# A change to a kernel

A Trainium2 kernel in raw Bass. Each change is traced through the code before it is run; then its result is given, and at the end why.

## The inputs

The reference program's inputs, by name, type and shape:

~~~text
x: float32 [6250, 128]
src: int32 [100000]
dst: int32 [100000]
edge_attr_128: float32 [100000, 128]
L0_gnn_W1: float32 [256, 128]
L0_gnn_b1: float32 [128]
L0_gnn_W2: float32 [128, 128]
L0_gnn_b2: float32 [128]
L0_gnn_W3: float32 [128, 128]
L0_gnn_b3: float32 [128]
L0_gnn_ln_w: float32 [128]
L0_gnn_ln_b: float32 [128]
L1_gnn_Wq: float32 [2, 128, 128]
L1_gnn_bq: float32 [2, 128]
L1_gnn_Wk: float32 [2, 128, 128]
L1_gnn_bk: float32 [2, 128]
L1_gnn_Wv: float32 [2, 128, 128]
L1_gnn_bv: float32 [2, 128]
L1_gnn_Wo: float32 [2, 128, 128]
L1_gnn_bo: float32 [2, 128]
L1_gnn_Wpos: float32 [2, 128, 128]
L1_gnn_bpos: float32 [2, 128]
L1_gnn_Wdeg: float32 [2, 1, 128]
L1_gnn_bdeg: float32 [2, 128]
L1_gnn_ln1_g: float32 [2, 128]
L1_gnn_ln1_b: float32 [2, 128]
L1_gnn_ln2_g: float32 [2, 128]
L1_gnn_ln2_b: float32 [2, 128]
L1_gnn_W1: float32 [2, 128, 512]
L1_gnn_b1: float32 [2, 512]
L1_gnn_W2: float32 [2, 512, 128]
L1_gnn_b2: float32 [2, 128]
~~~

## The kernel

This version passes the check below. Parts that the changes do not touch are left out, as marked.

~~~python
from contextlib import ExitStack
import concourse.bass as bass
from concourse import mybir
ALU = mybir.AluOpType
ACT = mybir.ActivationFunctionType
AX_X = mybir.AxisListType.X
F32 = mybir.dt.float32
BF16 = mybir.dt.bfloat16
I32 = mybir.dt.int32
ENGINE = mybir.EngineType
P = 128
N, E, D = 6250, 100000, 128
# ... lines 13 to 17 left out
NT = -(-N // P)
NPAD = NT * P
LAST_ROWS = N - (NT - 1) * P
CLAMPED = "the step tables are clamped to this range where they are built"
SHIFT = 7
AT_EDGES = 128
AT_TILES = -(-E // AT_EDGES)
QUAD, QUADS = 4, 8
BODY = QUAD * QUADS
AT_BODIES = -(-(AT_TILES + NT - 1) // BODY)
AT_STEPS = AT_BODIES * BODY
AT_QUADS = AT_BODIES * QUADS
KV_SLOTS = BODY // 2
ARENA = 14400
ES_SUB = 4
# ... lines 33 to 43 stand in the diff
assert GROUP * GROUPS == NT and P * SUBS[0][1] <= 512
class Table:
    def __init__(self, no, name, edges, tiles, steps, src):
        self.no, self.name, self.edges, self.tiles = no, name, edges, tiles
        self.chunks = -(-tiles // P)
        self.step_chunks = -(-steps // P)
        self.rows, self.steps = self.chunks * P, self.step_chunks * P
        self.last_start = E - edges
        self.repeated = tiles * edges - E
        self.src = src
# ... lines 54 to 60 stand in the diff
    with ctx:
        ctx.enter_context(nc.allow_non_contiguous_dma(reason="columns of indices and of small parameters"))
        def sb(name, shape, dt=F32):
            return ctx.enter_context(nc.sbuf_tensor(name, shape, dt))
        def sem(name):
            return ctx.enter_context(nc.semaphore(name))
        def sems(name, n):
            return [sem(f"{name}{i}") for i in range(n)]
# ... lines 69 to 74 left out
            T.nt_dram = dram(f"{T.name}_node_tile", [T.steps], I32)
        es_start_dram = dram("es_first_edge", [ES.steps], I32)
        xcur = sb("x_stream", [P, NT, D])
        q_all = sb("queries", [P, NT, D])
# ... lines 79 to 88 stand in the diff
        at_src = sb("at_src", [P, AT.steps], I32)
        es_dst = sb("es_dst", [P, ES.steps, ES_SUB])
        es_start = sb("es_start", [1, ES.steps], I32)
        es_nt = sb("es_nt", [1, ES.steps], I32)
        at_nt = sb("at_nt", [1, AT.steps], I32)
        idx_stage = sb("idx_stage", [P, 2, KV_SLOTS], I32)
        w1_0 = sb("w1_0", [P, 2, D])
        w2_0 = sb("w2_0", [P, D])
        w3_0 = sb("w3_0", [P, D])
        cols_0 = sb("cols_0", [P, 2])
        rows_0 = sb("rows_0", [P, 3, D])
        w_qkv = [sb(f"w_qkv{l}", [P, 3 * D]) for l in range(LAYERS)]
        wdeg_bc = [sb(f"wdeg_bc{l}", [P, 3 * D]) for l in range(LAYERS)]
        bqkv_bc = [sb(f"bqkv_bc{l}", [P, 3 * D]) for l in range(LAYERS)]
        w_o = [sb(f"w_o{l}", [P, D]) for l in range(LAYERS)]
        w_up = [sb(f"w_up{l}", [P, FF]) for l in range(LAYERS)]
        w_down = [sb(f"w_down{l}", [P, FF // P, D]) for l in range(LAYERS)]
        b_up = [sb(f"b_up{l}", [P, FF // P]) for l in range(LAYERS)]
        rows_l = [sb(f"rows_l{l}", [P, 2, D]) for l in range(LAYERS)]
        bn = sb("bn", [P, GROUP, 6])
        norm_stat = sb("norm_stat", [P, 5, GROUP])
        mean, gap, spread2, var_eps, rstd = (norm_stat[:, i, :] for i in range(5))
        att_s = [sb(f"att_self{u}", [P, 3, 4 * HEADS]) for u in range(2)]
        arena = sb("arena", [P, ARENA])
        bank = ctx.enter_context(nc.psum_tensor("bank", [P, 8, 512], F32))
# ... lines 114 to 116 left out
            def take(self, words):
                while self.at + words > self.regions[0].shape[1]:
                    self.regions.pop(0)
                    self.at = 0
                v = self.regions[0][:, self.at:self.at + words]
                self.at += words
                return v
        area = Area(arena[:, :], xcur[:, :, :].rearrange("p t d -> p (t d)"), q_all[:, :, :].rearrange("p t d -> p (t d)"))
        for T in TABLES:
            T.first = area.take(T.chunks).bitcast(I32)
# ... lines 127 to 139 left out
            T.rel = area.take(T.step_chunks * T.edges).rearrange("p (k e) -> p k e", e=T.edges)
        src_f = area.take(AT.steps).rearrange("p (k e) -> p k e", e=P)
        iota_s = area.take(AT.steps)
# ... lines 143 to 151 stand in the diff
        ones_b = area.take(P // 2).bitcast(BF16)
        src_i = area.take(2 * HIST_PAD)[0:HIST_ROWS, :].bitcast(I32).rearrange("p (a c) -> p a c", a=2)
        raw_qkv = [area.take(3 * D) for _ in range(LAYERS)]
        raw_pos = [area.take(D) for _ in range(LAYERS)]
        pos_t = [area.take(D) for _ in range(LAYERS)]
        raw_a = [area.take(3 * D) for _ in range(LAYERS)]
        bqkv_row = [area.take(3 * D)[0:1, :] for _ in range(LAYERS)]
# ... lines 159 to 168 stand in the diff
        dist = area.take(QUAD * P).rearrange("p (j n) -> p j n", j=QUAD)
        sel_t = area.take(2 * QUAD * P).rearrange("p (k j e) -> p k j e", k=2, j=QUAD)
        q_win = area.take(2 * QUAD * D).rearrange("p (k j d) -> p k j d", k=2, j=QUAD)
# ... lines 172 to 174 left out
        area = Area(arena[:, :])
# ... lines 176 to 204 left out
        s_rel = sem("rel_ready")
        s_relt = sem("rel_transposed")
        s_tab = sem("table_ready")
        s_nt_out = {T.name: sem(f"{T.name}_nt_written") for T in TABLES}
        s_nt_in = {T.name: sem(f"{T.name}_nt_loaded") for T in TABLES}
# ... lines 210 to 217 stand in the diff
        hist_mm = sem("hist_counted")
        s_degmm = sem("degree_summed")
        s_degdve = sem("degree_parts_ready")
# ... lines 221 to 224 left out
        n_ends = {"es": 0, "at": 0}
        n_rows = {"es": 0, "at": 0}
        W0_LOADS = 3 + 2 + 3
        WL_LOADS = LAYERS * (3 + 1 + 1 + 1 + 1 + 3 + 7 + 1 + 2)
        def sp_prepare(sp):
            sp.wait_ge(s_ends_zero, 1)
            for T in TABLES:
                e, full, tail = T.edges, (T.chunks - 1) * P, T.tiles - (T.chunks - 1) * P
                tiled = dst[0:(T.tiles - 1) * e].rearrange("(t e) -> t e", e=e)
                parts = []
                for c in range(T.chunks - 1):
                    parts += [(T.first[:, c:c + 1], tiled[c * P:(c + 1) * P, 0:1]),
                              (T.last[:, c:c + 1], tiled[c * P:(c + 1) * P, e - 1:e])]
                c = T.chunks - 1
                parts += [(T.first[0:tail - 1, c:c + 1], tiled[full:, 0:1]),
                          (T.last[0:tail - 1, c:c + 1], tiled[full:, e - 1:e]),
                          (T.first[tail - 1:tail, c:c + 1], column(dst[(T.tiles - 1) * e:(T.tiles - 1) * e + 1])),
                          (T.last[tail - 1:tail, c:c + 1], column(dst[E - 1:E]))]
# ... lines 243 to 246 left out
            for T in TABLES:
                e, last = T.edges, T.tiles - 1
                r = T.rows_dram
                parts = [(r[0:last, 0:e], dst[0:last * e].rearrange("(t e) -> t e", e=e)),
                         (r[last:last + 1, T.repeated:e], dst[last * e:E].rearrange("(o e) -> o e", o=1)),
                         (r[0:last, T.width - 1:T.width], dst[0:last * e].rearrange("(t e) -> t e", e=e)[:, 0:1]),
                         (r[last:last + 1, T.width - 1:T.width], column(dst[last * e:last * e + 1])),
                         (r[T.tiles:T.rows, T.width - 1:T.width], zero_i[0:T.rows - T.tiles, 0:1])]
# ... lines 255 to 257 left out
                for a in range(0, e, P):
                    parts.append((r[T.tiles:T.rows, a:a + P], neg1[0:T.rows - T.tiles, :]))
# ... lines 260 to 266 left out
        def sp_tables(sp):
            for T in TABLES:
                sp.wait_ge(s_rel, T.no + 1)
                sp.dma_start(T.nt_dram.rearrange("(k p) -> p k", p=P), T.nt_i).then_inc(s_nt_out[T.name], 16)
                n = 16
                if T is ES:
                    sp.dma_start(es_start_dram.rearrange("(k p) -> p k", p=P), T.start_i).then_inc(s_nt_out[T.name], 16)
                    n = 32
                sp.wait_ge(s_nt_out[T.name], n)
                sp.dma_start((es_nt if T is ES else at_nt)[:, :],
                             T.nt_dram.rearrange("(o s) -> o s", o=1)).then_inc(s_nt_in[T.name], 16)
                if T is ES:
                    sp.dma_start(es_start[:, :], es_start_dram.rearrange("(o s) -> o s", o=1)).then_inc(s_nt_in[T.name], 16)
        def act_load_weights(act):
            act.wait_ge(s_ends_zero, 1)
            act.dma_start(src_i[:, 0, 0:HIST_COLS], src.rearrange("(p c) -> p c", p=HIST_ROWS)).then_inc(s_src, 16)
# ... lines 283 to 289 left out
            for l in range(LAYERS):
# ... lines 291 to 296 left out
                cols = [w["ln1_g"], w["ln1_b"], w["bpos"], w["bdeg"], w["Wdeg"].rearrange("o d -> (o d)"), w["ln2_g"], w["ln2_b"]]
                loads += [(cols_l[l][:, i:i + 1], column(c)) for i, c in enumerate(cols)]
# ... lines 299 to 303 left out
        def pool_prepare(pool):
# ... lines 305 to 308 left out
            pool.memset(ones_f[:, :], 1.0)
            pool.memset(ident[:, :], 1.0)
            pool.memset(half_neg[:, :], -0.5).then_inc(s_const, 1)
            pool.iota(iota_i, [[1, AT.steps]], base=0, channel_multiplier=0)
            pool.iota(step_id_i, [[P, AT.step_chunks]], base=0, channel_multiplier=1)
            pool.iota(node_id_i, [[P, NT]], base=0, channel_multiplier=1).then_inc(s_iota, 1)
            pool.wait_ge(s_const, 1)
            pool.affine_select(out=tri, in_=tri, pattern=[[1, P]], compare_op=ALU.is_ge, fill=0.0, base=0, channel_multiplier=-1)
            pool.affine_select(out=ident[:, :], in_=ident[:, :], pattern=[[1, P]], compare_op=ALU.is_equal, fill=0.0, base=0,
                               channel_multiplier=-1).then_inc(s_identity, 1)
        def pool_gather_rows(pool):
            for T in TABLES:
                pool.wait_ge(s_rows[T.name], n_rows[T.name])
                pool.wait_ge(s_tile_i, T.no + 1)
                for k in range(T.step_chunks):
                    pool.indirect_dma_start(T.step_rows[:, k, :], None, T.rows_dram,
                                            bass.IndirectOffsetOnAxis(T.tile_i[:, k:k + 1], 0)).then_inc(s_got[T.name], 16)
        chain = [0]
        def link(dve, ins):
            chain[0] += 1
            ins.then_inc(s_dve, 1)
            dve.wait_ge(s_dve, chain[0])
        def dve_prepare(dve):
            for T in TABLES:
                dve.memset(T.first, 0)
# ... lines 334 to 337 left out
            link(dve, dve.memset(agg[:, :, :], 0.0))
            dve.wait_ge(s_iota, 1)
            dve.tensor_copy(iota_s, iota_i)
# ... lines 341 to 348 stand in the diff
                link(dve, dve.tensor_scalar(T.last, T.last, SHIFT, None, ALU.arith_shift_right))
                dve.scalar_tensor_tensor(out=T.ones_steps[:, :, 1], in0=T.last, scalar=1.0, in1=T.first, op0=ALU.add,
                                         op1=ALU.subtract).then_inc(s_steps, 1)
            dve.wait_ge(s_src, 16)
            dve.tensor_scalar(src_i[:, 1, :], src_i[:, 0, :], SHIFT, None, ALU.arith_shift_right)
            link(dve, dve.tensor_scalar(src_i[:, 0, :], src_i[:, 0, :], P - 1, None, ALU.bitwise_and))
            dve.tensor_copy(src_lo[:, :], src_i[:, 0, :])
            link(dve, dve.tensor_copy(src_hi[:, :], src_i[:, 1, :]))
            for T in TABLES:
                dve.wait_ge(s_incl, T.no + 1)
                link(dve, dve.tensor_copy(T.incl, small(T, 0)))
# ... lines 360 to 362 left out
            for T in TABLES:
# ... lines 364 to 366 left out
                if T is ES:
                    dve.tensor_scalar(T.start_i, sums[:, :, 0], float(T.edges), float(T.last_start), ALU.mult, ALU.min)
                dve.tensor_scalar(T.tile_i, sums[:, :, 0], float(T.rows - 1), None, ALU.min).then_inc(s_tile_i, 1)
            dve_weights(dve)
            for T in TABLES:
                dve.wait_ge(s_got[T.name], 16 * T.step_chunks)
                link(dve, dve.tensor_scalar(T.ftile_i, T.step_rows[:, :, T.width - 1], SHIFT, None, ALU.arith_shift_right))
                link(dve, dve.tensor_tensor(T.ftile, T.ftile_i, T.off, ALU.subtract))
                link(dve, dve.tensor_tensor(T.ftile, T.ftile, T.step_id, ALU.add))
                link(dve, dve.tensor_scalar(T.ftile, T.ftile, 0.0, float(NT - 1), ALU.max, ALU.min))
                dve.tensor_copy(T.nt_i, T.ftile)
                link(dve, dve.tensor_scalar(T.nt_nodes, T.ftile, float(P), None, ALU.mult))
                for k in range(T.step_chunks):
                    rel = T.nt_nodes[:, k:k + 1]
                    if T is ES:
                        last = dve.tensor_scalar(T.rel[:, k, :], T.step_rows[:, k, 0:T.edges], rel, None, ALU.subtract)
                    else:
                        last = dve.tensor_scalar(T.rel[:, k, :], T.step_rows[:, k, 0:T.edges], -1.0, rel, ALU.mult, ALU.add)
# ... lines 385 to 388 left out
            dve.tensor_copy(es_dst[:, :, :].rearrange("p (k s) j -> p k s j", s=P),
                            bank[:, 6:8, :].rearrange("p b (j s) -> p b s j", s=P)).then_inc(s_tab, 1)
            dve.wait_ge(s_relt, 2)
            dve.tensor_copy(at_negdst[:, :], bank[:, 2:4, :].rearrange("p b c -> p (b c)")[:, 0:AT.steps])
            dve.tensor_copy(at_src[:, :], bank[:, 4:6, :].rearrange("p b c -> p (b c)")[:, 0:AT.steps]).then_inc(s_tab, 1)
# ... lines 394 to 428 left out
        def pe_prepare(pe):
            pe.wait_ge(s_identity, 1)
            for T in TABLES:
                pe.wait_ge(s_steps, T.no + 1)
                last = pe.matmul(small(T, 0), tri, T.ones_steps[:, :, 1], start=True, stop=T.chunks == 1, skip_group_check=True)
                for c in range(T.chunks - 1):
                    last = pe.matmul(small(T, 0)[:, c + 1:], ones_b, T.ones_steps[:, c:c + 1, 1].to_broadcast([P, T.chunks - 1 - c]),
                                     start=False, stop=c == T.chunks - 2, skip_group_check=True)
# ... lines 437 to 455 left out
            for l in range(LAYERS):
# ... lines 457 to 459 left out
                pe.matmul(b, ones_f[0:1, :], bqkv_row[l], start=False, stop=False)
# ... lines 461 to 463 left out
            for k in range(ES.step_chunks):
                for j in range(ES_SUB):
                    last = pe.transpose(bank[:, 6 + k, j * P:(j + 1) * P],
                                        ES.rel[:, k, :].rearrange("s (p j) -> s p j", j=ES_SUB)[:, :, j], ident[:, :])
# ... lines 468 to 472 left out
            last.then_inc(s_relt, 1)
        def sp_edge_sums(sp):
            sp.wait_ge(s_nt_in["es"], 32)
# ... lines 476 to 553 stand in the diff
            dve.wait_ge(s_degpow, 2)
            link(dve, dve.tensor_scalar(stat[:, 5:6], stat[:, 5:6], 1e-6, None, ALU.add))
            link(dve, dve.reciprocal(stat[:, 6:7], stat[:, 5:6]))
            link(dve, dve.tensor_scalar(deg[:, :], deg[:, :], stat[:, 6:7], None, ALU.mult))
        def pool_degree(pool):
            pool.memset(stat[:, 4:5], 0.5).then_inc(s_degpow, 1)
            pool.wait_ge(s_degdve, 3)
            pool.wait_ge(s_degpow, 1)
            pool.tensor_tensor(stat[:, 5:6], stat[:, 3:4], stat[:, 4:5], ALU.pow).then_inc(s_degpow, 1)
# ... lines 563 to 578 left out
        def node_view(buf, g, u, lo=0, hi=D):
            base, t = tiles_at(g, u)
            return buf[:, bass.ds(base, t), lo:hi]
        def rows_of(d, g, u, whole):
            base, t = tiles_at(g, u)
            return d[bass.ds(base * P, whole * P), :].rearrange("(t p) c -> p t c", p=P)
        class Phase:
# ... lines 586 to 593 left out
            def wait_last(self, eng, name, u, n):
                if not (isinstance(n, int) and self.at(name, u, n) == 0):
                    eng.wait_ge(self.s(name, u), self.at(name, u, n))
# ... lines 597 to 613 left out
        def sp_dense(sp, F):
# ... lines 615 to 625 left out
            def body(g, last):
                for u in range(2):
                    if F.kind == MLP:
                        F.wait_last(sp, "x1", u, g)
                        transfer(x, xb[u], g, u, last, False, s("loaded", u))
                    if F.kind == FINAL:
                        F.wait_last(sp, "xob", u, g)
                        transfer(x1_dram, t1[u], g, u, last, False, s("loaded", u))
                for u in range(2):
                    if F.kind == MLP:
                        sp.wait_ge(s("x1", u), F.at("x1", u, g + 1))
                        transfer(x1_dram, xo[u], g, u, last, True, s("saved", u))
                    if F.pre is not None:
                        sp.wait_ge(s("biased", u), F.at("biased", u, g + 1))
                        base, t = tiles_at(g, u)
                        sp.dma_start(kv_dram[F.pre][bass.ds(base * P, t * P), :].rearrange("(t p) c -> p t c", p=P),
                                     qkv[u][:, 0:t, D:3 * D]).then_inc(s("kv_out", u), 16)
                    if F.kind == FINAL:
                        sp.wait_ge(s("y", u), F.at("y", u, g + 1))
                        transfer(out, xo[u], g, u, last, True, s("saved", u))
            return body
        def pool_rstd(pool, F, count):
            pool.wait_ge(F.s("var", 0), F.at("var", 0, count))
            pool.tensor_tensor(rstd, var_eps, half_neg[:, :], ALU.pow).then_inc(F.s("rstd", 0), 1)
        def pool_dense(pool, F):
            s, l = F.s, F.pre
            def body(g, last):
                if F.kind == MLP:
                    pool_rstd(pool, F, F.norms * g + 1)
                    for u in range(2):
# ... lines 656 to 658 left out
                        pool.tensor_copy(agg_s[u][:, 0:t, :], node_view(agg, g, u, 0, D)).then_inc(s("agg_s", u), 1)
                    for i in range(1, F.norms):
                        pool_rstd(pool, F, F.norms * g + i + 1)
                else:
                    lp = F.post
                    for u in range(2):
                        t = SUBS[u][1]
                        F.wait_last(pool, "xo", u, g)
                        pool.tensor_tensor(xb[u][:, 0:t, :], node_view(xcur, g, u),
                                           rows_l[lp][:, 0:1, :].to_broadcast([P, t, D]), ALU.add).then_inc(s("xb", u), 1)
                    pool_rstd(pool, F, F.norms * g + 1)
                    for u in range(2):
                        t = SUBS[u][1]
                        if F.kind == FINAL:
                            pool.wait_ge(s("loaded", u), F.at("loaded", u, 16 * (g + 1)))
                            pool.tensor_tensor(xob[u][:, 0:t, :], xo[u][:, 0:t, :], t1[u][:, 0:t, :], ALU.add).then_inc(s("zw", u), 1)
                            pool.wait_ge(s("zw", u), F.at("zw", u, g + 1))
                            pool.tensor_tensor(xob[u][:, 0:t, :], xob[u][:, 0:t, :],
                                               rows_l[lp][:, 1:2, :].to_broadcast([P, t, D]), ALU.add).then_inc(s("xob", u), 1)
                        else:
                            pool.tensor_tensor(xob[u][:, 0:t, :], xo[u][:, 0:t, :],
                                               rows_l[lp][:, 1:2, :].to_broadcast([P, t, D]), ALU.add).then_inc(s("xob", u), 1)
                    if F.pre is not None:
                        pool_rstd(pool, F, F.norms * g + 2)
                if F.pre is not None:
# ... lines 684 to 689 left out
                    for u in range(2):
                        t = SUBS[u][1]
                        pool.wait_ge(s("qkv_out", u), F.at("qkv_out", u, SUBS[u][1] * (g + 1)))
                        pool.tensor_tensor(qkv[u][:, 0:t, :], qkv[u][:, 0:t, :],
                                           bqkv_bc[l][:, :].unsqueeze(1).to_broadcast([P, t, 3 * D]), ALU.add).then_inc(s("biased", u), 1)
# ... lines 695 to 703 left out
        def pe_dense(pe, F):
            s = F.s
            def body(g, last):
# ... lines 707 to 772 left out
        def act_dense(act, F):
            s = F.s
            def move(u, wait, n, dest, done, func=ACT.Copy, bias=None, from_bank=None):
# ... lines 776 to 779 left out
            def body(g, last):
                if F.kind == MLP:
                    for u in range(2):
                        move(u, "t", 2 * g + 1, t_sb[u], "t_sb", ACT.Relu)
                    for u in range(2):
                        move(u, "aggt", g + 1, agg_t[u], "aggt_sb")
                    for u in range(2):
                        move(u, "h1", g + 1, h1_t[u], "h1_sb", ACT.Relu, cols_0[:, 0:1], H_BANK[u][0])
                    for u in range(2):
                        move(u, "h2", g + 1, h2_t[u], "h2_sb", ACT.Relu, cols_0[:, 1:2], H_BANK[u][1])
                    for u in range(2):
                        t = SUBS[u][1]
                        act.wait_ge(s("zr", u), F.at("zr", u, g + 1))
                        act.activation(xob[u][:, 0:t, :], z[u][:, 0:t, :], ACT.Relu).then_inc(s("xh", u), 1)
                else:
                    for u in range(2):
                        move(u, "aggt", g + 1, t_sb[u], "aggt_sb")
                    for u in range(2):
                        move(u, "t", F.norms_t * g + 1, t_sb[u], "t_sb")
                    for k in range(FF // P):
                        for u in range(2):
                            if k == 0 and F.pre is not None:
                                F.wait_last(act, "kv_out", u, 16 * g)
                            move(u, "up", (FF // P) * g + k + 1, hid[u][:, k * 512:(k + 1) * 512], "up_sb", ACT.Gelu,
                                 b_up[F.post][:, k:k + 1], H_BANK[u][k % 2])
                if F.pre is not None:
                    for u in range(2):
                        move(u, "t", F.norms_t * (g + 1), t_sb[u], "t_sb")
                    for u in range(2):
                        t = SUBS[u][1]
                        act.wait_ge(s("att", u), F.at("att", u, g + 1))
                        act.activation(node_view(agg, g, u, D, MW), att_s[u][:, 2, 0:t * HEADS].rearrange("p (t h) -> p t h", h=HEADS),
                                       ACT.Exp).then_inc(s("ex", u), 1)
            return body
        def dve_dense(dve, F):
            s, see, mark = F.s, F.see, F.mark
            def norm_pair(g, n, rows, dest, done=None, pre_wait=None):
# ... lines 817 to 831 left out
                dve.scalar_tensor_tensor(out=var_eps, in0=gap, scalar=0.25, in1=spread2, op0=ALU.mult, op1=ALU.add).then_inc(s("var", 0), 1)
# ... lines 833 to 839 left out
            def body(g, last):
                F.begin()
                if F.kind == MLP:
# ... lines 843 to 858 left out
                    for u in range(2):
                        t = SUBS[u][1]
                        F.wait_last(dve, "saved", u, 16 * g)
                        dve.tensor_tensor(xo[u][:, 0:t, :], z[u][:, 0:t, :], xob[u][:, 0:t, :], ALU.add).then_inc(s("x1", u), 1)
# ... lines 863 to 867 left out
                else:
# ... lines 869 to 878 left out
                    for u in range(2):
                        t = SUBS[u][1]
                        dve.tensor_tensor(z[u][:, 0:t, :].rearrange("p t (h c) -> p t h c", h=HEADS),
                                          node_view(agg, g, u).rearrange("p t (h c) -> p t h c", h=HEADS),
                                          att_s[u][:, 1, 0:t * HEADS].rearrange("p (t h o) -> p t h o", h=HEADS, o=1)
                                          .to_broadcast([P, t, HEADS, HD]), ALU.mult).then_inc(s("an", u), 1)
                    for u in range(2):
# ... lines 886 to 890 left out
                        dve.tensor_tensor(xo[u][:, 0:t, :], bank[:, O_BANK[u], 0:t * P].rearrange("p (t d) -> p t d", d=D),
                                          xb[u][:, 0:t, :], ALU.add).then_inc(s("xo", u), 1)
                    norm_pair(g, 0, lambda u, t: xo[u][:, t, :], lambda u, t: z[u][:, t, :], "z",
                              lambda u: dve.wait_ge(s("xo", u), F.at("xo", u, g + 1)))
                    for u in range(2):
# ... lines 896 to 898 left out
                        dve.tensor_tensor(xo[u][:, 0:t, :], bank[:, O_BANK[u], 0:t * P].rearrange("p (t d) -> p t d", d=D),
                                          xob[u][:, 0:t, :], ALU.add).then_inc(s("y", u), 1)
# ... lines 901 to 937 left out
        def clip_logits(dve, F, g, u, n):
# ... lines 939 to 943 left out
            dve.tensor_tensor(a[:, 2, 0:n], a[:, 2, 0:n], a[:, 1, 0:n], ALU.mult).then_inc(F.s("att", u), 1)
# ... lines 945 to 950 left out
        class Attention:
            def __init__(self):
                self.kv_in = sems("kv_loaded", KV_SLOTS // QUAD)
                self.qw_in = sems("q_loaded", 2)
# ... lines 955 to 975 left out
        def pool_attention(pool, l):
            k0 = l * AT_QUADS
            def body(i, first, last):
                for r in range(QUADS):
                    slot = r % (KV_SLOTS // QUAD)
                    k = i * QUADS + r
                    if not (first and r < KV_SLOTS // QUAD):
                        pool.wait_ge(Z.msg, k0 + k - KV_SLOTS // QUAD + 1)
                    if slot == 0:
                        half = r * QUAD // KV_SLOTS
                        pool.tensor_copy(idx_stage[:, half, :], at_src[:, bass.ds(i * BODY + r * QUAD, KV_SLOTS)]).then_inc(Z.idx, 1)
                        pool.wait_ge(Z.idx, (k0 // QUADS + i) * 2 + half + 1)
                    pool.sem_inc(Z.turn, 1)
                    for j in range(QUAD):
                        n = slot * QUAD + j
                        pool.indirect_dma_start(kv[:, n, :], None, kv_dram[l], bass.IndirectOffsetOnAxis(idx_stage[:, half, n:n + 1], 0)
                                                ).then_inc(Z.kv_in[slot], 16)
            run_bodies(pool, body)
        def sp_attention(sp, l):
            k0 = l * AT_QUADS
            def body(i, first, last):
                for r in range(QUADS):
                    k = i * QUADS + r
                    _, tiles = nc.values_load_multi_w_load_instructions(
                        at_nt[0:1, bass.ds(i * BODY + r * QUAD, QUAD)], engines=(ENGINE.SP,), min_val=0, max_val=NT - 1, skip_runtime_bounds_check_because=CLAMPED)
                    if not (first and r < 2):
                        sp.wait_ge(Z.qe, k0 + k - 1)
                    for j in range(QUAD):
                        sp.dma_start(q_win[:, r % 2, j, :], q_all[:, bass.ds(tiles[j], 1), :].rearrange("p t d -> p (t d)")
                                     ).then_inc(Z.qw_in[r % 2], 16)
            run_bodies(sp, body)
        def act_attention(act, l):
            k0 = l * AT_QUADS
            def select(k, r, step, first):
# ... lines 1010 to 1017 left out
                act.activation(sel[:, r % QUADS, :, :], dist, ACT.Relu, scale=-1.0, bias=1.0).then_inc(Z.sel, 1)
# ... lines 1019 to 1024 left out
            def body(i, first, last):
                for r in range(QUADS):
                    k = i * QUADS + r
                    if not (last and r + 2 >= QUADS):
                        copy_t(k + 2, r + 2)
                    if not (last and r + 3 >= QUADS):
                        select(k + 3, r + 3, (i * QUADS + r + 3) * QUAD, False)
                    act.wait_ge(Z.logit, k0 + k + 1)
                    act.activation(msg[:, r % 2, :, D:MW], att[:, r % 2, 2, :].rearrange("p (j h) -> p j h", j=QUAD),
                                   ACT.Exp).then_inc(Z.ex, 1)
# ... lines 1035 to 1040 left out
        def pe_attention(pe, l):
# ... lines 1042 to 1065 left out
            def body(i, first, last):
                for r in range(QUADS):
                    k = i * QUADS + r
                    if not (last and r + 2 >= QUADS):
                        spread(k + 2, r + 2, i)
                    if not (first and r == 0):
                        sums(k - 1, (r - 1) % QUADS)
                    if not (last and r + 3 >= QUADS):
                        transposes(k + 3, r + 3)
# ... lines 1075 to 1081 left out
        def dve_attention(dve, l):
            k0 = l * AT_QUADS
            HALF = QUADS // 2
            def load_tiles(step, n):
                _, tiles = nc.values_load_multi_w_load_instructions(
                    at_nt[0:1, bass.ds(step, n)], engines=(ENGINE.DVE,), min_val=0, max_val=NT - 1, skip_runtime_bounds_check_because=CLAMPED)
                return tiles
            def add(k, j, tile):
# ... lines 1090 to 1093 left out
                dve.tensor_tensor(a, bank[:, ATT_BANK[2] + j, 0:MW], a, ALU.add).then_inc(Z.added, 1)
            def weigh(k, r):
# ... lines 1096 to 1099 left out
                dve.tensor_tensor(msg[:, r % 2, :, 0:D].rearrange("p j (h c) -> p j h c", h=HEADS),
                                  kv[:, s:s + QUAD, D:2 * D].rearrange("p j (h c) -> p j h c", h=HEADS),
                                  msg[:, r % 2, :, D:MW].unsqueeze(3).to_broadcast([P, QUAD, HEADS, HD]), ALU.mult).then_inc(Z.msg, 1)
            def body(i, first, last):
                for r in range(QUADS):
                    k = i * QUADS + r
                    a = att[:, r % 2, :, :]
                    s = r * QUAD % KV_SLOTS
                    dve.wait_ge(Z.qe, k0 + k + 1)
                    dve.wait_ge(Z.kv_in[s // QUAD], 16 * QUAD * (k0 * QUAD // KV_SLOTS + i * (QUADS * QUAD // KV_SLOTS) + r * QUAD // KV_SLOTS + 1))
                    dve.tensor_tensor(prod[:, r % 2, :, :], bank[:, ATT_BANK[1][r % 2], :].rearrange("p (j d) -> p j d", j=QUAD),
                                      kv[:, s:s + QUAD, 0:D], ALU.mult).then_inc(Z.prod, 1)
                    behind = 0 if first and r < HALF else 2
                    if r % HALF == 0:
                        tiles = load_tiles((k - behind) * QUAD, (HALF - 2 + behind) * QUAD)
                    def join(j):
                        if not (first and r < 2):
                            add(k - 2, j, tiles[(r % HALF - 2 + behind) * QUAD + j])
                    join(0)
                    dve.wait_ge(Z.prod, k0 + k + 1)
                    dve.tensor_reduce(a[:, 0, :], prod[:, r % 2, :, :].rearrange("p j (h c) -> p (j h) c", h=HEADS), AX_X,
                                      ALU.add).then_inc(Z.att, 1)
                    join(1)
                    if not (first and r == 0):
                        weigh(k - 1, (r - 1) % QUADS)
                    dve.wait_ge(Z.att, 3 * (k0 + k) + 1)
                    dve.tensor_tensor(a[:, 1, :], a[:, 0, :], a[:, 0, :], ALU.is_equal).then_inc(Z.att, 1)
                    join(2)
                    dve.tensor_scalar(a[:, 2, :], a[:, 0, :], -CLIP, CLIP, ALU.max, ALU.min).then_inc(Z.att, 1)
                    join(3)
                    dve.wait_ge(Z.att, 3 * (k0 + k) + 3)
                    dve.tensor_tensor(a[:, 2, :], a[:, 2, :], a[:, 1, :], ALU.mult).then_inc(Z.logit, 1)
            run_bodies(dve, body)
            weigh(AT_QUADS - 1, QUADS - 1)
            tiles = load_tiles(AT_STEPS - 2 * QUAD, 2 * QUAD)
            for n, tile in enumerate(tiles):
                add(AT_QUADS - 2 + n // QUAD, n % QUAD, tile)
        def dense_done(eng, F):
            for u in range(2):
                eng.wait_ge(F.s("q_out", u), F.at("q_out", u, GROUPS))
                eng.wait_ge(F.s("kv_out", u), F.at("kv_out", u, 16 * GROUPS))
            eng.wait_ge(dense_chain, F.chain_base + GROUPS * F.chain_len)
        def attention_done(eng, l):
            eng.wait_ge(Z.added, (l + 1) * AT_STEPS)
# ... lines 1144 to 1155 left out
            run_groups(dve, dve_dense(dve, phases[LAYERS]))
        @block.sync
        def _(sp):
# ... lines 1159 to 1165 stand in the diff
                    sp.wait_ge(s_nt_in["at"], 16)
                    for u in range(2):
                        sp.wait_ge(phases[0].s("saved", u), 16 * GROUPS)
# ... lines 1169 to 1171 left out
            run_groups(sp, sp_dense(sp, phases[LAYERS]))
            for u in range(2):
                sp.wait_ge(phases[LAYERS].s("saved", u), phases[LAYERS].at("saved", u, 16 * (GROUPS + u)))
# ... lines 1175 to 1182 stand in the diff
                act_attention(act, l)
                attention_done(act, l)
            run_groups(act, act_dense(act, phases[LAYERS]))
        @block.gpsimd
        def _(pool):
# ... lines 1188 to 1194 stand in the diff
                pool_attention(pool, l)
                attention_done(pool, l)
            run_groups(pool, pool_dense(pool, phases[LAYERS]))
# ... lines 1198 to 1211 left out
def kernel(**inputs):
# ... lines 1213 to 1221 left out
    out = nc.dram_tensor("out_0_dram", (N, D), F32, kind="ExternalOutput").ap()
# ... lines 1223 to 1225 left out
~~~

## The check

Each version is built for the chip and then run in the instruction-level simulator with its race detector on. The run must end, and the outputs must be finite and agree with the reference within bounds. A version can fail by a data race, a semaphore race, a deadlock, NaN or inf, wrong values, a read of memory that it has not written, or a refusal by the build. The simulator fills memory that was never written with NaN and refuses most reads of bytes that still belong to an earlier tile.

## Change 1, to the kernel above

~~~diff
--- before.py
+++ after.py
@@ -33,11 +33,14 @@
 ES_EDGES = P * ES_SUB
 ES_TILES = -(-E // ES_EDGES)
 ES_SLOTS = 4
-ES_BODIES = -(-(ES_TILES + NT - 1) // ES_SLOTS)
+ES_BODIES = -(-(ES_TILES + NT - 1) // (2 * ES_SLOTS))
+ES_ROUNDS = 2 * ES_BODIES
+ES_STEPS = ES_ROUNDS * ES_SLOTS
+DVE_SLOTS = 2
 HIST_ROWS = 125
 HIST_COLS = E // HIST_ROWS
-HIST_BODY = -(-HIST_COLS // ES_BODIES)
-HIST_PAD = HIST_BODY * ES_BODIES
+HIST_ROUND = -(-HIST_COLS // ES_ROUNDS)
+HIST_PAD = HIST_ROUND * ES_ROUNDS
 GROUP = 7
 GROUPS = NT // GROUP
 SUBS = ((0, 4), (4, 3))
@@ -54,7 +57,7 @@
         self.width = edges * (2 if src else 1) + 1
 def gnn_kernel(nc, A, out):
     x, src, dst, edge_attr = A["x"], A["src"], A["dst"], A["edge_attr_128"]
-    ES = Table(0, "es", ES_EDGES, ES_TILES, ES_BODIES * ES_SLOTS, False)
+    ES = Table(0, "es", ES_EDGES, ES_TILES, ES_STEPS, False)
     AT = Table(1, "at", AT_EDGES, AT_TILES, AT_STEPS, True)
     TABLES = (ES, AT)
     ctx = ExitStack()
@@ -79,10 +82,13 @@
         agg = sb("aggregate", [P, NT, MW])
         iota_n = sb("iota_n", [P, P])
         ident = sb("ident", [P, P])
-        hist_iota = sb("hist_iota", [P, P, HIST_BODY], BF16)
+        hist_iota = sb("hist_iota", [P, P, HIST_ROUND], BF16)
         src_lo = sb("src_lo", [HIST_ROWS, HIST_PAD], BF16)
         src_hi = sb("src_hi", [HIST_ROWS, HIST_PAD], BF16)
         deg = sb("degree", [P, NT])
+        node_mask = sb("node_mask", [P, NT])
+        deg_tmp = sb("degree_parts", [P, NT])
+        stat = sb("degree_stats", [P, 8])
         half_neg = sb("minus_half", [P, GROUP])
         ones_f = sb("ones_f", [P, P])
         at_negdst = sb("at_negdst", [P, AT.steps])
@@ -143,9 +149,6 @@
         iota_i = area.take(AT.steps).bitcast(I32)
         step_id_i = area.take(AT.step_chunks).bitcast(I32)
         node_id_i = area.take(NT).bitcast(I32)
-        node_mask = area.take(NT)
-        deg_tmp = area.take(NT)
-        stat = area.take(8)
         neg1 = area.take(P).bitcast(I32)
         zero_i = area.take(2 * P).bitcast(I32)
         tri = area.take(P // 2).bitcast(BF16)
@@ -159,10 +162,11 @@
         cols_l = [area.take(7 + FF // P) for _ in range(LAYERS)]
         bc_l = [area.take(3 * P).rearrange("p (i n) -> p i n", i=3) for _ in range(LAYERS)]
         area = Area(arena[:, :])
-        es_attr = area.take(ES_SLOTS * ES_SUB * D).rearrange("p (s j d) -> p s j d", s=ES_SLOTS, j=ES_SUB)
-        es_sel = area.take(ES_SLOTS * ES_SUB * P).rearrange("p (s j n) -> p s j n", s=ES_SLOTS, j=ES_SUB)
-        oh_lo = area.take(P * HIST_BODY // 2)[0:HIST_ROWS, :].bitcast(BF16).rearrange("p (n c) -> p n c", c=HIST_BODY)
-        oh_hi = area.take(NT * HIST_BODY // 2)[0:HIST_ROWS, :].bitcast(BF16).rearrange("p (n c) -> p n c", c=HIST_BODY)
+        es_attr = area.take(2 * ES_SLOTS * ES_SUB * D).rearrange("p (h s j d) -> p h s j d", h=2, s=ES_SLOTS, j=ES_SUB)
+        es_sel = area.take(2 * ES_SLOTS * ES_SUB * P).rearrange("p (h s j n) -> p h s j n", h=2, s=ES_SLOTS, j=ES_SUB)
+        es_dist = area.take(ES_SUB * P).rearrange("p (j n) -> p j n", j=ES_SUB)
+        oh_lo, oh_hi = [[area.take(-(-n * HIST_ROUND // 2))[0:HIST_ROWS, :].bitcast(BF16)[:, 0:n * HIST_ROUND]
+                         .rearrange("p (n c) -> p n c", c=HIST_ROUND) for h in range(2)] for n in (P, NT)]
         area = Area(arena[:, :])
         kv = area.take(KV_SLOTS * 2 * D).rearrange("p (s c) -> p s c", s=KV_SLOTS)
         sel = area.take(QUADS * QUAD * P).rearrange("p (k j n) -> p k j n", k=QUADS, j=QUAD)
@@ -210,8 +214,10 @@
         s_wprep = sem("weights_mixed")
         s_wmm = sem("weight_products")
         s_identity = sem("identity_ready")
-        es_in = sems("es_attr_loaded", ES_SLOTS)
-        es_sel_ready = sem("es_sel_ready")
+        es_in = sems("es_attr_loaded", 2 * ES_SLOTS)
+        es_sel_dve = sem("es_sel_ready_dve")
+        es_sel_act = sem("es_sel_ready_act")
+        es_dist_ready = sem("es_dist_ready")
         es_summed = sem("es_summed")
         es_added = sem("es_added")
         hist_oh = sem("hist_onehots_ready")
@@ -341,8 +347,8 @@
             dve.tensor_copy(iota_n[:, :], iota_i[:, 0:P])
             for T in TABLES:
                 dve.tensor_copy(T.step_id, step_id_i[:, 0:T.step_chunks])
-            dve.tensor_scalar(node_mask, node_id_i, float(N), None, ALU.is_lt)
-            link(dve, dve.tensor_copy(hist_iota[:, :, :], iota_i[:, 0:P].unsqueeze(2).to_broadcast([P, P, HIST_BODY])))
+            dve.tensor_scalar(node_mask[:, :], node_id_i, float(N), None, ALU.is_lt)
+            link(dve, dve.tensor_copy(hist_iota[:, :, :], iota_i[:, 0:P].unsqueeze(2).to_broadcast([P, P, HIST_ROUND])))
             for T in TABLES:
                 dve.wait_ge(s_ends[T.name], n_ends_total(T))
                 dve.tensor_scalar(T.first, T.first, SHIFT, None, ALU.arith_shift_right)
@@ -476,78 +482,112 @@
             sp.wait_ge(s_tab, 2)
             def body(i, first):
                 _, starts = nc.values_load_multi_w_load_instructions(
-                    es_start[0:1, bass.ds(i * ES_SLOTS, ES_SLOTS)], engines=(ENGINE.SP,), min_val=0, max_val=E - ES_EDGES, skip_runtime_bounds_check_because=CLAMPED)
-                for s in range(ES_SLOTS):
+                    es_start[0:1, bass.ds(i * 2 * ES_SLOTS, 2 * ES_SLOTS)], engines=(ENGINE.SP,), min_val=0, max_val=E - ES_EDGES,
+                    skip_runtime_bounds_check_because=CLAMPED)
+                for n in range(2 * ES_SLOTS):
                     if not first:
-                        sp.wait_ge(es_summed, (i - 1) * ES_SLOTS + s + 1)
-                    sp.dma_start(es_attr[:, s, :, :],
-                                 edge_attr[bass.ds(starts[s], ES_EDGES), :].rearrange("(p j) d -> p j d", j=ES_SUB)
-                                 ).then_inc(es_in[s], 16)
+                        sp.wait_ge(es_summed, (i - 1) * 2 * ES_SLOTS + n + 1)
+                    sp.dma_start(es_attr[:, n // ES_SLOTS, n % ES_SLOTS, :, :],
+                                 edge_attr[bass.ds(starts[n], ES_EDGES), :].rearrange("(p j) d -> p j d", j=ES_SUB)
+                                 ).then_inc(es_in[n], 16)
             body(0, True)
             with sp.Fori(1, ES_BODIES) as i:
                 body(i, False)
+        def run_rounds(eng, body):
+            body(0, True, False)
+            with eng.Fori(1, ES_BODIES - 1) as i:
+                body(i, False, False)
+            body(ES_BODIES - 1, False, True)
+        def act_edge_sums(act):
+            act.wait_ge(s_tab, 2)
+            act.wait_ge(s_nt_out["at"], 16)
+            def build(m, h, first):
+                for s in range(DVE_SLOTS, ES_SLOTS):
+                    count = m * (ES_SLOTS - DVE_SLOTS) + s - DVE_SLOTS
+                    if not (first and s == DVE_SLOTS):
+                        act.wait_ge(es_sel_act, count)
+                    for j in range(ES_SUB):
+                        last = act.activation(es_dist[:, j, :], iota_n[:, :], ACT.Abs, scale=-1.0,
+                                              bias=es_dst[:, bass.ds(m * ES_SLOTS + s, 1), j])
+                    last.then_inc(es_dist_ready, 1)
+                    act.wait_ge(es_dist_ready, count + 1)
+                    if not (isinstance(m, int) and m < 2):
+                        act.wait_ge(es_summed, (m - 2) * ES_SLOTS + s + 1)
+                    act.activation(es_sel[:, h, s, :, :], es_dist, ACT.Relu, scale=-1.0, bias=1.0).then_inc(es_sel_act, 1)
+            def body(i, first, last):
+                for h in range(2):
+                    build(i * 2 + h, h, first and h == 0)
+            run_rounds(act, body)
         def pe_edge_sums(pe):
             def body(i, first, last_body):
-                for s in range(ES_SLOTS):
-                    pe.wait_ge(es_in[s], 16 * (i + 1))
-                    pe.wait_ge(es_sel_ready, i * ES_SLOTS + s + 1)
-                    if not first:
-                        pe.wait_ge(es_added, (i - 1) * ES_SLOTS + s + 1)
-                    for j in range(ES_SUB):
-                        last = pe.matmul(bank[:, 4 + s, 0:D], es_sel[:, s, j, :], es_attr[:, s, j, :],
-                                         start=j == 0, stop=j == ES_SUB - 1)
-                    last.then_inc(es_summed, 1)
-                pe.wait_ge(hist_oh, i + 1)
-                for c in range(HIST_BODY):
-                    last = pe.matmul(bank[:, 0, 0:NT], oh_lo[:, :, c], oh_hi[:, :, c], start=first and c == 0,
-                                     stop=last_body and c == HIST_BODY - 1, skip_group_check=True)
-                last.then_inc(hist_mm, 1)
-            body(0, True, False)
-            with pe.Fori(1, ES_BODIES - 1) as i:
-                body(i, False, False)
-            body(ES_BODIES - 1, False, True)
+                for h in range(2):
+                    m = i * 2 + h
+                    for s in range(ES_SLOTS):
+                        pe.wait_ge(es_in[h * ES_SLOTS + s], 16 * (i + 1))
+                        if s < DVE_SLOTS:
+                            pe.wait_ge(es_sel_dve, m * DVE_SLOTS + s + 1)
+                        else:
+                            pe.wait_ge(es_sel_act, m * (ES_SLOTS - DVE_SLOTS) + s - DVE_SLOTS + 1)
+                        if not (first and h == 0):
+                            pe.wait_ge(es_added, (m - 1) * ES_SLOTS + s + 1)
+                        for j in range(ES_SUB):
+                            last = pe.matmul(bank[:, 4 + s, 0:D], es_sel[:, h, s, j, :], es_attr[:, h, s, j, :],
+                                             start=j == 0, stop=j == ES_SUB - 1)
+                        last.then_inc(es_summed, 1)
+                    pe.wait_ge(hist_oh, m + 1)
+                    for c in range(HIST_ROUND):
+                        last = pe.matmul(bank[:, 0, 0:NT], oh_lo[h][:, :, c], oh_hi[h][:, :, c], start=first and h == 0 and c == 0,
+                                         stop=last_body and h == 1 and c == HIST_ROUND - 1, skip_group_check=True)
+                    last.then_inc(hist_mm, 1)
+            run_rounds(pe, body)
             pe.wait_ge(s_degdve, 1)
-            pe.matmul(bank[:, 1, 0:NT], ones_f[:, :], deg_tmp, start=True, stop=True).then_inc(s_degmm, 1)
+            pe.matmul(bank[:, 1, 0:NT], ones_f[:, :], deg_tmp[:, :], start=True, stop=True).then_inc(s_degmm, 1)
             pe.wait_ge(s_degdve, 2)
-            pe.matmul(bank[:, 1, 64:64 + NT], ones_f[:, :], deg_tmp, start=True, stop=True).then_inc(s_degmm, 1)
+            pe.matmul(bank[:, 1, 64:64 + NT], ones_f[:, :], deg_tmp[:, :], start=True, stop=True).then_inc(s_degmm, 1)
         def dve_edge_sums(dve):
             dve.wait_ge(s_nt_in["es"], 32)
             dve.wait_ge(s_tab, 2)
-            def body(i, first):
-                if not first:
-                    dve.wait_ge(hist_mm, i)
-                cols = bass.ds(i * HIST_BODY, HIST_BODY)
-                dve.tensor_tensor(oh_lo, hist_iota[0:HIST_ROWS, :, :],
-                                  src_lo[:, cols].unsqueeze(1).to_broadcast([HIST_ROWS, P, HIST_BODY]), ALU.is_equal)
-                dve.tensor_tensor(oh_hi, hist_iota[0:HIST_ROWS, 0:NT, :],
-                                  src_hi[:, cols].unsqueeze(1).to_broadcast([HIST_ROWS, NT, HIST_BODY]),
+            dve.wait_ge(s_nt_out["at"], 16)
+            def build(m, h):
+                if not (isinstance(m, int) and m < 2):
+                    dve.wait_ge(hist_mm, m - 1)
+                cols = bass.ds(m * HIST_ROUND, HIST_ROUND)
+                dve.tensor_tensor(oh_lo[h], hist_iota[0:HIST_ROWS, :, :],
+                                  src_lo[:, cols].unsqueeze(1).to_broadcast([HIST_ROWS, P, HIST_ROUND]), ALU.is_equal)
+                dve.tensor_tensor(oh_hi[h], hist_iota[0:HIST_ROWS, 0:NT, :],
+                                  src_hi[:, cols].unsqueeze(1).to_broadcast([HIST_ROWS, NT, HIST_ROUND]),
                                   ALU.is_equal).then_inc(hist_oh, 1)
+                for s in range(DVE_SLOTS):
+                    if not (isinstance(m, int) and m < 2):
+                        dve.wait_ge(es_summed, (m - 2) * ES_SLOTS + s + 1)
+                    dve.tensor_tensor(es_sel[:, h, s, :, :], iota_n[:, :].unsqueeze(1).to_broadcast([P, ES_SUB, P]),
+                                      es_dst[:, bass.ds(m * ES_SLOTS + s, 1), :].rearrange("p s j -> p (s j)").unsqueeze(2)
+                                      .to_broadcast([P, ES_SUB, P]), ALU.is_equal).then_inc(es_sel_dve, 1)
+            def body(i, first, last):
                 _, tiles = nc.values_load_multi_w_load_instructions(
-                    es_nt[0:1, bass.ds(i * ES_SLOTS, ES_SLOTS)], engines=(ENGINE.DVE,), min_val=0, max_val=NT - 1, skip_runtime_bounds_check_because=CLAMPED)
-                for s in range(ES_SLOTS):
-                    if not first:
-                        dve.wait_ge(es_summed, (i - 1) * ES_SLOTS + s + 1)
-                    dve.tensor_tensor(es_sel[:, s, :, :], iota_n[:, :].unsqueeze(1).to_broadcast([P, ES_SUB, P]),
-                                      es_dst[:, bass.ds(i * ES_SLOTS + s, 1), :].rearrange("p s j -> p (s j)").unsqueeze(2)
-                                      .to_broadcast([P, ES_SUB, P]), ALU.is_equal).then_inc(es_sel_ready, 1)
-                for s in range(ES_SLOTS):
-                    dve.wait_ge(es_summed, i * ES_SLOTS + s + 1)
-                    if not (first and s == 0):
-                        dve.wait_ge(es_added, i * ES_SLOTS + s)
-                    a = agg[:, bass.ds(tiles[s], 1), 0:D].rearrange("p t d -> p (t d)")
-                    dve.tensor_tensor(a, bank[:, 4 + s, 0:D], a, ALU.add).then_inc(es_added, 1)
-            body(0, True)
-            with dve.Fori(1, ES_BODIES) as i:
-                body(i, False)
-            dve.wait_ge(hist_mm, ES_BODIES)
+                    es_nt[0:1, bass.ds(i * 2 * ES_SLOTS, 2 * ES_SLOTS)], engines=(ENGINE.DVE,), min_val=0, max_val=NT - 1,
+                    skip_runtime_bounds_check_because=CLAMPED)
+                for h in range(2):
+                    m = i * 2 + h
+                    if not (last and h == 1):
+                        build(m + 1, 1 - h)
+                    for s in range(ES_SLOTS):
+                        dve.wait_ge(es_summed, m * ES_SLOTS + s + 1)
+                        if not (first and h == 0 and s == 0):
+                            dve.wait_ge(es_added, m * ES_SLOTS + s)
+                        a = agg[:, bass.ds(tiles[h * ES_SLOTS + s], 1), 0:D].rearrange("p t d -> p (t d)")
+                        dve.tensor_tensor(a, bank[:, 4 + s, 0:D], a, ALU.add).then_inc(es_added, 1)
+            build(0, 0)
+            run_rounds(dve, body)
+            dve.wait_ge(hist_mm, ES_ROUNDS)
             link(dve, dve.tensor_scalar(deg[:, :], bank[:, 0, 0:NT], 1.0, None, ALU.add))
-            dve.tensor_tensor(deg_tmp, deg[:, :], node_mask, ALU.mult).then_inc(s_degdve, 1)
+            dve.tensor_tensor(deg_tmp[:, :], deg[:, :], node_mask[:, :], ALU.mult).then_inc(s_degdve, 1)
             dve.wait_ge(s_degmm, 1)
             link(dve, dve.tensor_reduce(stat[:, 0:1], bank[:, 1, 0:NT], AX_X, ALU.add))
             link(dve, dve.tensor_scalar(stat[:, 1:2], stat[:, 0:1], 1.0 / N, None, ALU.mult))
             link(dve, dve.tensor_scalar(deg[:, :], deg[:, :], stat[:, 1:2], None, ALU.subtract))
-            link(dve, dve.tensor_tensor(deg[:, :], deg[:, :], node_mask, ALU.mult))
-            dve.tensor_tensor(deg_tmp, deg[:, :], deg[:, :], ALU.mult).then_inc(s_degdve, 1)
+            link(dve, dve.tensor_tensor(deg[:, :], deg[:, :], node_mask[:, :], ALU.mult))
+            dve.tensor_tensor(deg_tmp[:, :], deg[:, :], deg[:, :], ALU.mult).then_inc(s_degdve, 1)
             dve.wait_ge(s_degmm, 2)
             link(dve, dve.tensor_reduce(stat[:, 2:3], bank[:, 1, 64:64 + NT], AX_X, ALU.add))
             dve.tensor_scalar(stat[:, 3:4], stat[:, 2:3], 1.0 / (N - 1), None, ALU.mult).then_inc(s_degdve, 1)
@@ -1159,7 +1199,7 @@
             sp_prepare(sp)
             sp_tables(sp)
             sp_edge_sums(sp)
-            sp.wait_ge(es_added, ES_BODIES * ES_SLOTS)
+            sp.wait_ge(es_added, ES_STEPS)
             for l in range(LAYERS):
                 run_groups(sp, sp_dense(sp, phases[l]))
                 if l == 0:
@@ -1175,8 +1215,9 @@
         @block.scalar
         def _(act):
             act_load_weights(act)
+            act_edge_sums(act)
             act.wait_ge(s_w0, 16 * W0_LOADS)
-            act.wait_ge(es_added, ES_BODIES * ES_SLOTS)
+            act.wait_ge(es_added, ES_STEPS)
             for l in range(LAYERS):
                 run_groups(act, act_dense(act, phases[l]))
                 dense_done(act, phases[l])
@@ -1188,7 +1229,7 @@
             pool_prepare(pool)
             pool_gather_rows(pool)
             pool_degree(pool)
-            pool.wait_ge(es_added, ES_BODIES * ES_SLOTS)
+            pool.wait_ge(es_added, ES_STEPS)
             for l in range(LAYERS):
                 run_groups(pool, pool_dense(pool, phases[l]))
                 dense_done(pool, phases[l])
~~~

### Trace

1. Hunks in order.
 - Constants: `ES_BODIES`, `ES_ROUNDS`, `ES_STEPS`, `DVE_SLOTS`, `HIST_ROUND`, `HIST_PAD`.
 - Table: ES now gets `ES_STEPS`.
 - SBUF: `hist_iota`, `src_lo`, `src_hi` resized; `node_mask`, `deg_tmp`, `stat` leave the preparation area for their own tensors.
 - Arena: `es_attr` and `es_sel` doubled, new `es_dist`, `oh_lo` and `oh_hi` in two halves.
 - Semaphores: 8 `es_in`, `es_sel_dve`, `es_sel_act`, `es_dist_ready`.
 - `dve_prepare`: new names only.
 - Edge phase: SP, a new ACT part, PE and DVE rewritten; banks 0, 1 and 4 to 7.
 - Engine blocks: waits for `ES_STEPS`; `act_edge_sums` added.

2. Numbers. NT = 49, ES_TILES = 196, 196+48 = 244. ES_BODIES = ceil(244/8) = 31, ES_ROUNDS = 62, ES_STEPS = 248. ES.step_chunks is 2 for 244 and for 248, so the tables stay at 256 entries. HIST_ROUND = ceil(800/62) = 13, HIST_PAD = 806. Are steps 244 to 247 harmful? `T.tile_i` is clamped to row 255, `ftile` to 0..48 and `start_i` to `last_start`; rows from 196 on are filled from `neg1`, whose name indicates -1, matching no column. Its memset and the fill of the 6 pad columns of `src_i` are in left-out lines.

3. SBUF space. Added: 196+196+32 = 424 bytes. Removed: `hist_iota` 128·1·2 = 256, `src_lo` and `src_hi` 96 each. The net is about -24 bytes before padding, so there is no growth to worry about.

4. Arena words: `es_attr` 0..4096, `es_sel` 4096..8192, `es_dist` 8192..8704, `oh_lo` two of 832 to 10368, `oh_hi` two of 319 to 11006. The limit is 14400. `oh_hi` bitcast gives 638 bf16, cut to 637 = 49·13, so the rearrange divides.

5. The phase used to end at word 2048+2048+896+343 = 5335 and now overlays more of the preparation data. Which preparation reads can outlive the start?
 - `T.nt_i` and `T.start_i` are read by SP's DMAs. DVE and ACT now hold at `wait_ge(s_nt_out["at"], 16)`. SP issues that DMA only after `sp.wait_ge(s_nt_out[T.name], n)` with n = 32 for ES, so both are covered. SP itself waits for each of these in `sp_tables`.
 - Gathers into `step_rows` are waited for through `s_got` by DVE, before `s_tab`.
 - PE's weight products and transposes precede `last.then_inc(s_relt, 1)`. The Trainium skill's TensorE page says matmuls start and complete in program order, so `s_relt` ≥ 2 covers them, and `s_tab` 2 follows it.
 - `node_mask`, `deg_tmp`, `stat` are read after the phase; they were moved out. Pool's early memset of `stat[:, 4:5]` now touches a private tensor.
 ACT's weight DMAs into `raw_*` and `cols_l` are consumed by `dve_weights`, whose waits are left out, and by PE's weight products; the call of `dve_weights` precedes `s_tab`.

6. SP. Body 0 fills slots 0 to 7; body 1, n = 0 waits `es_summed` ≥ 1; body 30, n = 7 waits 29·8+8 = 240, which is PE's step 239, the last user of slot 7. `es_in[n]` reaches 16·(i+1) and has one DMA in flight, since `es_summed` follows PE's wait on it. The last read of `es_start` ends at index 248 of 256.

7. ACT operands. `bias=es_dst[:, bass.ds(...), j]` is [P,1] fp32 in SBUF, a pointer bias that the ScalarE page allows. The result is |dst − iota|, then Relu(1 − d): exactly 1 on equality, 0 otherwise for integers. `iota_n` and `es_dst` are written by DVE before `s_tab` 2. `es_dist` is written by four activations, and the last one's increment is waited for (`count + 1`) before Relu reads it; with ACT strict FIFO the earlier three are done.

8. ACT loop. m = 0: s = 2 has count 0 and no wait; s = 3 has count 1 and waits `es_sel_act` ≥ 1, so Relu has finished reading `es_dist`. m = 2, s = 2: waits `es_sel_act` ≥ 4, then `es_summed` ≥ 3, which is round 0 slot 2, the last reader of half 0 slot 2. m = 61, s = 3: count 123, `es_summed` ≥ 240. The Fori runs i = 1..29 with symbolic m, so `isinstance` is false and the wait is emitted. ACT touches only slots 2 and 3, DVE only 0 and 1.

9. PE. Round 0 slot 2 waits `es_sel_act` ≥ 1; slot 1 waits `es_sel_dve` ≥ 2. Round 1 slot 0 waits `es_added` ≥ 1, freeing bank 4. Round 61 slot 3 waits `es_sel_act` ≥ 124 and `es_added` ≥ 60·4+4 = 244. Bank 0's histogram starts only at round 0, column 0; the edge groups are in banks 4 to 7, so `start` of one does not clear another's bits. Those banks held transposes until DVE copied them; PE's `es_in` wait comes after SP's `s_tab` wait.

10. DVE. `build(0, 0)` stands before the rounds; body 0 does `build(1,1)`, adds round 0, `build(2,0)`, adds round 1. `build(2,0)` waits `hist_mm` ≥ 1 and `es_summed` 1, 2: from DVE, PE's round 0 needs only `hist_oh` 1 and selectors already issued. Middle i = 10: `build(21,1)` waits `hist_mm` ≥ 20, meaning rounds 0..19, the last reader of half 1. Last body: `build(61,1)` and then none, 62 builds. Columns end at 61·13+13 = 806. `hist_mm` is finally waited at 62.

11. Is there a cycle? `build(m+1)` needs PE round m−1 including its histogram, and that needs `hist_oh` ≥ m, incremented by `build(m−1)`. The adds of round m−1 are already done. ACT needs `es_summed` from two rounds back. PE round m needs adds of round m−1, issued earlier on DVE. No cycle arises. ACT's block runs after its DMA issue, and nothing printed before it in the preparation waits on later ACT work.

12. The end of the phase. `es_added` = 248 can be reached while PE still reads `oh_lo[1]` (9536..10368) and `oh_hi[1]` (10687..11006) for round 61. Who writes the arena then? DVE waits `hist_mm`. Pool first passes `s_degdve` 3, after `hist_mm`. ACT's first `move` waits on PE results, issued behind the histogram. SP is the exception: `transfer(x, xb[u], ...)` in group 0 has no x1 wait. It is safe only if `xb` avoids those words. The lines that place `xb` are left out, so this remains open; in the passing version `xb` had to avoid `oh` at 4096..5335 likewise.

13. DVE's operands: `src_lo[:, cols]` starts at 26·m bytes, a multiple of the bf16 size. SBUF operands with steps of 13 elements along the free axis are legal for PE. Eight registers per body on DVE is below the sixteen of `load_tiles`; SP's eight exceed its earlier four.

14. Weighing. No printed line fails: every buffer half has a wait for its reader, the counts match, and the moved tensors remove the long-lived data from the overlay. The riskiest new access is the wider overlay of the preparation data, closed by `wait_ge(s_nt_out["at"], 16)` and `s_tab`. The remaining doubt is `xb` against the relocated one-hots, which would be a data race. The forecast is a pass.

Verdict before the run: it passes the check (chance of passing: 83 in 100).

### Result

The version passed the check.

## Why change 1 passed

A near version failed with a data race:

~~~text
RaceCondition: Single-core race (core 0)
WRITE(arena) without proper synchronization with prior op READ(arena) that updates at_nt_written to 16, but this WRITE only waited on at_nt_written >= 0. The prior op is SDMA packets on HWDGE queue of SP (qSPDynamicHW) engines 0,1,2,3,4,5,6,7,8,9,10,11,12,13,14,15 (#48 on engine 0).
Prior Instruction I-5066 :  SP DMACopy wait:S[rel_ready]>=2 out=[dt.int32@at_node_tile_set:[[1, 128], [128, 7], [1, 1]]] in=[dt.int32@arena_set+5536:[[14400, 128], [1, 7], [1, 1]]] queue=qSPDynamicHW mode=Copy oob_is_err=True cce_op=AluOpType.bypass single_packet=False ant_dge_precooked=True  update:S[at_nt_written]+=16
[cut]
~~~

From that version to this one (the hunks that bear on the fault; 4 others are left out):

~~~diff
--- before.py
+++ after.py
@@ -501,4 +501,5 @@
         def act_edge_sums(act):
             act.wait_ge(s_tab, 2)
+            act.wait_ge(s_nt_out["at"], 16)
             def build(m, h, first):
                 for s in range(DVE_SLOTS, ES_SLOTS):
@@ -541,10 +542,11 @@
             run_rounds(pe, body)
             pe.wait_ge(s_degdve, 1)
-            pe.matmul(bank[:, 1, 0:NT], ones_f[:, :], deg_tmp, start=True, stop=True).then_inc(s_degmm, 1)
+            pe.matmul(bank[:, 1, 0:NT], ones_f[:, :], deg_tmp[:, :], start=True, stop=True).then_inc(s_degmm, 1)
             pe.wait_ge(s_degdve, 2)
-            pe.matmul(bank[:, 1, 64:64 + NT], ones_f[:, :], deg_tmp, start=True, stop=True).then_inc(s_degmm, 1)
+            pe.matmul(bank[:, 1, 64:64 + NT], ones_f[:, :], deg_tmp[:, :], start=True, stop=True).then_inc(s_degmm, 1)
         def dve_edge_sums(dve):
             dve.wait_ge(s_nt_in["es"], 32)
             dve.wait_ge(s_tab, 2)
+            dve.wait_ge(s_nt_out["at"], 16)
             def build(m, h):
                 if not (isinstance(m, int) and m < 2):
~~~

The version holds because the larger edge-phase buffers start only after SP's DMA has finished reading the attention table's `T.nt_i`.

In the near version, `dma_start(T.nt_dram..., T.nt_i)` for `at` reads arena word 5536 on, 7 columns (the printed row step of 14400 is the arena's width in words). DVE and ACT waited for `s_tab` 2, which DVE raises. Nothing printed on that path waits for SP's read, and the message says the writer had only `at_nt_written >= 0`.

Each `es_sel` slot takes 512 words, so half 0, slot 2 is 5120 to 5632 and covers 5536. ACT builds slots 2 and 3, so its Relu in `build(0, 0, ...)` is the likely writer; the message cuts that instruction off.

Now both engines run `wait_ge(s_nt_out["at"], 16)` first. That semaphore's only printed increment is this DMA's, so 16 means its full count has arrived. The Trainium skill's DMA page says only then has all the data landed, so the source has been read.

In the kernel before the change the phase ended at 2048+2048+896+343 = 5335, below 5536. The layout protected the read, with no wait. The rule comes from the message, and the lines from the code.

On a chip. No chip run of this version is shown, and a pass in the simulator leaves that open.

The trace in hindsight. The forecast was right. Step 5 decided it: it asked which reads outlive the start of the phase, found `T.nt_i`, and named the new wait on both engines. It did not work out which buffer meets the table; on the printed offset it is `es_sel` half 0, slot 2, written by ACT. DVE's slots 0 and 1 and its one-hots miss that word.



Step 12 left open whether `xb` meets the last round's one-hots; the simulator reported no such race, though the placing lines stay left out. Step 2 rested on unprinted fills, and step 5 on the unprinted waits of `dve_weights`.

To carry over. When overlaid buffers in a shared arena grow, compare their new word ranges with every earlier DMA's source there, and check that each new writer is ordered after that DMA's completion, directly or through another engine's wait.
